# A change to a kernel

A Trainium2 kernel in raw Bass. Each change is traced through the code before it is run; then its result is given, and at the end why.

## The inputs

From the reference program:

~~~python
kernel_name = 'mk_early_fusion_d1_tok_img768_r4_623f56'
~~~

The reference program's inputs, by name, type and shape:

~~~text
x: float32 [32, 3, 112, 112]
txt: float32 [32, 32, 192]
L0_tok_pl_w: float32 [192, 3, 16, 16]
L0_tok_pl_b: float32 [192]
L0_tok_pl_dw: float32 [192, 1, 3, 3]
L0_tok_pl_pw: float32 [192, 192, 1, 1]
L0_tok_pl_pwb: float32 [192]
L0_tok_pg_w1: float32 [192, 768, 1, 1]
L0_tok_pg_b1: float32 [192]
L0_tok_pg_dw: float32 [192, 1, 3, 3]
L0_tok_pg_pw: float32 [192, 192, 1, 1]
L0_tok_pg_pwb: float32 [192]
L0_tok_pg_w2: float32 [192, 192, 1, 1]
L0_tok_pg_b2: float32 [192]
L0_tok_alpha: float32 [1, 192, 1, 1]
L0_tok_f1_dw: float32 [192, 1, 3, 3]
L0_tok_f1_pw: float32 [192, 192, 1, 1]
L0_tok_f1_pwb: float32 [192]
L0_tok_f2_dw: float32 [192, 1, 3, 3]
L0_tok_f2_pw: float32 [192, 192, 1, 1]
L0_tok_f2_pwb: float32 [192]
L0_tok_f3_dw: float32 [192, 1, 3, 3]
L0_tok_f3_pw: float32 [192, 192, 1, 1]
L0_tok_f3_pwb: float32 [192]
L0_tok_ln_g: float32 [192]
L0_tok_ln_b: float32 [192]
L0_tok_cls: float32 [1, 1, 192]
L0_attn_w_norm1: float32 [192]
L0_attn_W_in: float32 [384, 192]
L0_attn_W_gate: float32 [384, 192]
L0_attn_W_xproj: float32 [128, 384]
L0_attn_W_dt: float32 [384, 96]
L0_attn_b_dt: float32 [384]
L0_attn_A_log: float32 [384, 16]
L0_attn_D_skip: float32 [384]
L0_attn_W_out: float32 [192, 384]
L0_attn_w_ffn_norm: float32 [192]
L0_attn_W_up: float32 [512, 192]
L0_attn_W_gate_ffn: float32 [512, 192]
L0_attn_W_down: float32 [192, 512]
L0_ffn_ln1_g: float32 [192]
L0_ffn_ln1_b: float32 [192]
L0_ffn_in_proj_w: float32 [576, 192]
L0_ffn_in_proj_b: float32 [576]
L0_ffn_out_proj_w: float32 [192, 192]
L0_ffn_out_proj_b: float32 [192]
L0_ffn_ln2_g: float32 [192]
L0_ffn_ln2_b: float32 [192]
L0_ffn_router_w: float32 [8, 192]
L0_ffn_router_b: float32 [8]
L0_ffn_w1: float32 [8, 192, 768]
L0_ffn_b1: float32 [8, 768]
L0_ffn_w2: float32 [8, 768, 192]
L0_ffn_b2: float32 [8, 192]
~~~

## The kernel

This version passes the check below. Parts that the changes do not touch are left out, as marked.

~~~python
import itertools
from contextlib import ExitStack
import numpy as np
import concourse.bass as bass
from concourse import mybir
F32 = mybir.dt.float32
BF16 = mybir.dt.bfloat16
I32 = mybir.dt.int32
ALU = mybir.AluOpType
ACT = mybir.ActivationFunctionType
AX = mybir.AxisListType
B = 32
D = 192
HD = D // 2
GRID = 7
PATCHES = GRID * GRID
TXT = 32
S = 1 + PATCHES + TXT
# ... lines 19 to 21 left out
BANK = 512
class Own:
    def __init__(self, eng, sem, base=0):
        self.eng, self.sem, self.base, self.n = eng, sem, base, 0
# ... lines 26 to 29 left out
    def need(self, n):
        self.eng.wait_ge(self.sem, self.base + n)
# ... lines 32 to 37 left out
V_F_DW = 30
V_PL_PWB = 84
V_PG_PWB = 86
V_PG_B2 = 88
V_F1_B = 90
V_F2_B = 92
V_ALPHA = 94
V_NORM1 = 96
V_FFN_NORM = 98
V_LN1_G = 100
V_LN1_B = 102
V_LN2_G = 104
V_LN2_B = 106
V_B_DT = 108
V_DSKIP = 111
V_QB = 114
# ... lines 54 to 60 stand in the diff
    ROW = GRID + 1
    IMG = ROW * ROW
    PADC = IM * IMG
    EDGE = ROW + 1
    ROWS = IM * ROW - 1
    with ExitStack() as ctx:
        def sb(name, shape, dt=F32):
            return ctx.enter_context(nc.sbuf_tensor(name, shape, dt))
        sems = []
        def sem(name):
            sems.append(ctx.enter_context(nc.semaphore(name)))
            return sems[-1]
        wp = sb("wp", [128, 2, 3, D])
        hd = sb("hd", [128, 2, PIX])
        wc = sb("wc", [128, KT, 2 * D])
        pwm = sb("pwm", [128, 3, D])
        wf = sb("wf", [HD, 4, 2, D])
        vec = sb("vec", [128, V_N])
        gate = sb("gate", [HD, 8])
# ... lines 80 to 89 stand in the diff
        TG = sb("TG", [HD, 2, NP])
        R2 = sb("R2", [HD, 2, NP])
        T0 = P1[0:PATCHES].rearrange("p k n -> p (k n)")[:, 0:B * D].rearrange("p (b c) -> p b c", b=B)
        rows = sb("rows", [PATCHES, 3, D])
        st = sb("st", [PATCHES, IM, 6])
        mv = sb("mv", [PATCHES, B, 2])
        ve = sb("ve", [PATCHES, B])
        rs = sb("rs", [PATCHES, B])
        nh = sb("nh", [PATCHES, B])
        psC = ctx.enter_context(nc.psum_tensor("psC", [128, 3, BANK], F32))
# ... lines 100 to 113 stand in the diff
        s_own = sem("a_own_dve"); s_ownp = sem("a_own_pool"); s_owna = sem("a_own_act")
        def padded(p, k, c):
            v = p[:, k, EDGE + c * PADC:EDGE + (c + 1) * PADC]
# ... lines 117 to 142 stand in the diff
        def _(sp):
# ... lines 144 to 149 stand in the diff
                sp.dma_start(xc[:, c % 2], xcol.rearrange("(t p) n -> p t n", p=128)[:, :, c * NP:(c + 1) * NP]
                             ).then_inc(s_x[c % 2], 16)
            sp.dma_start(H[0:1, :, :], cls_row.rearrange("(a n) c -> a n c", a=1)).then_inc(s_cls, 16)
            sp.dma_start(H[1 + PATCHES:S, :, :], txt.rearrange("b t c -> t b c")).then_inc(s_cls, 16)
            for c in range(CH):
                sp.wait_ge(s_t1, c + 1)
                sp.dma_start(H[1:1 + PATCHES, c * IM:(c + 1) * IM, :], T0[:, c * IM:(c + 1) * IM, :]).then_inc(s_out, 16)
            sp.wait_ge(s_out, 16 * CH)
            sp.wait_ge(s_cls, 32)
        @block.tensor
        def _(pe):
            pe.wait_ge(s_wp, 32)
            for ch in range(3):
                for xt in range(2):
                    n = 2 * ch + xt
                    if n >= 3:
                        pe.wait_ge(s_hadv, n - 2)
                    for bt in range(2):
                        mm = pe.matmul(psC[:, n % 3, 0:D], hd[:, bt, xt * 128:(xt + 1) * 128], wp[:, bt, ch, :],
                                       start=bt == 0, stop=bt == 1)
# ... lines 170 to 180 stand in the diff
                mm.then_inc(s_conv, 1)
            def pair(ps, w, d):
                for m in range(2):
                    for k in range(2):
                        mm = pe.matmul(ps[0:HD, m, 0:NP], w[:, k, m * HD:(m + 1) * HD], d(k),
# ... lines 186 to 197 stand in the diff
                    if w > 2:
                        pe.wait_ge(s_r2, w - 2)
                    for m in range(2):
                        pe.matmul(psA[0:HD, m, 0:NP], pwm[:, 0, m * HD:(m + 1) * HD], dense(D1, 0),
                                  start=True, stop=False)
                        mm = pe.matmul(psA[0:HD, m, 0:NP], pwm[0:64, 1, m * HD:(m + 1) * HD], dense(D1, 1)[0:64],
                                       start=False, stop=True)
                    mm.then_inc(s_loc, 1)
                    if w > 1:
                        pe.wait_ge(s_r1, w - 1)
                    for m in range(2):
                        pe.matmul(psB[0:HD, m, 0:NP], pwm[:, 2, m * HD:(m + 1) * HD], dense(D1, 2),
                                  start=True, stop=False)
                        mm = pe.matmul(psB[0:HD, m, 0:NP], pwm[64:128, 1, m * HD:(m + 1) * HD], dense(D1, 1)[64:128],
                                       start=False, stop=True)
                    mm.then_inc(s_g, 1)
                    pe.wait_ge(s_lev, w + 1)
                    pe.wait_ge(s_gev, w + 1)
                    pair(psA, wf[:, 0], lambda k: G2[:, k, :]).then_inc(s_w2, 1)
# ... lines 217 to 247 stand in the diff
        def _(act):
            act.dma_start(wc[:, :, 0:128], w_pl.rearrange("(t p) o -> p t o", p=128)[:, :, 0:128]).then_inc(s_wc, 16)
            act.dma_start(wc[:, :, 128:192], w_pl.rearrange("(t p) o -> p t o", p=128)[:, :, 128:192]).then_inc(s_wc, 16)
            act.dma_start(pwm[:], pw_mix).then_inc(s_small, 16)
# ... lines 252 to 258 stand in the diff
            own.did(act.activation(gate[:, 2:4], gate[:, 0:2], ACT.Copy, bias=0.5, scale=-0.5))
            n = own.did(act.activation(gate[:, 0:2], gate[:, 0:2], ACT.Copy, bias=0.5, scale=0.5))
            own.need(n)
            for k in range(2):
                own.did(act.activation(gate[:, 4 + k:5 + k], vec[0:HD, V_PG_B2 + k:V_PG_B2 + k + 1], ACT.Copy,
                                       scale=gate[:, k:k + 1]))
# ... lines 265 to 270 stand in the diff
                    act.wait_ge(s_pad, 1)
                    act.wait_ge(s_padp, 1)
                for t in range(3):
# ... lines 274 to 301 stand in the diff
                        act.wait_ge(s_h, w)
                        act.wait_ge(s_w2, w)
                    for k in range(2):
                        act.activation(L2[:, k, w, :], psA[0:HD, k, 0:NP], ACT.Identity,
                                       bias=vec[0:HD, V_PL_PWB + k:V_PL_PWB + k + 1])
                        i = act.activation(LS[:, k, :], psA[0:HD, k, 0:NP], ACT.Identity,
                                           bias=gate[:, 6 + k:7 + k], scale=gate[:, 2 + k:3 + k])
                    i.then_inc(s_lev, 1)
                    act.wait_ge(s_g, w + 1)
                    for k in range(2):
                        i = act.activation(G2[:, k, :], psB[0:HD, k, 0:NP], ACT.Gelu,
                                           bias=vec[0:HD, V_PG_PWB + k:V_PG_PWB + k + 1])
                    i.then_inc(s_gev, 1)
                    act.wait_ge(s_w2, w + 1)
                    for k in range(2):
                        i = act.activation(TG[:, k, :], psA[0:HD, k, 0:NP], ACT.Identity,
                                           bias=gate[:, 4 + k:5 + k], scale=gate[:, k:k + 1])
                    i.then_inc(s_tg, 1)
                if 0 <= w - 1 < CH:
                    c = w - 1
                    act.wait_ge(s_f[0], c + 1)
                    for k in range(2):
                        i = act.activation(padded(PF[1], k, c),
                                           psB[0:HD, k, 0:NP].rearrange("p (i r c) -> p i r c", i=IM, r=GRID),
                                           ACT.Relu, bias=vec[0:HD, V_F1_B + k:V_F1_B + k + 1])
                    i.then_inc(s_r1, 1)
                if 0 <= w - 2 < CH:
                    c = w - 2
                    act.wait_ge(s_f[1], c + 1)
                    if c > 0:
                        act.wait_ge(s_lr, c)
                    for k in range(2):
                        i = act.activation(R2[:, k, :], psA[0:HD, k, 0:NP], ACT.Relu,
                                           bias=vec[0:HD, V_F2_B + k:V_F2_B + k + 1])
                    i.then_inc(s_r2, 1)
        @block.vector
        def _(v):
            own = Own(v, s_own)
            v.memset(P1[:], 0.0).then_inc(s_pad, 1)
            for n in range(6):
# ... lines 342 to 353 stand in the diff
                    i = own.did(v.bn_stats(st[:, b % IM, :], T0[:, b, :]))
                own.need(i)
                for b in range(c * IM, (c + 1) * IM):
                    v.bn_aggr(mv[:, b, :], st[:, b % IM, :]).then_inc(s_mv, 1)
            def norm_rows(c):
                v.wait_ge(s_rs, c + 1)
                for b in range(c * IM, (c + 1) * IM):
                    i = own.did(v.tensor_scalar(T0[:, b, :], T0[:, b, :], mv[:, b, 0:1], rs[:, b:b + 1], ALU.subtract, ALU.mult))
                own.need(i)
                t = T0[:, c * IM:(c + 1) * IM, :]
                i = own.did(v.tensor_tensor(t, t, rows[:, 1:2, :].broadcast_to([PATCHES, IM, D]), ALU.mult))
# ... lines 365 to 370 stand in the diff
                    if w > 0:
                        v.wait_ge(s_g, w)
                    dw(v, own, P1, D1, range(3), w, V_DW, s_dw1)
                if 0 <= w - 1 < CH:
                    v.wait_ge(s_h, w)
                    if w > 1:
                        v.wait_ge(s_f[0], w - 1)
                    dw(v, own, PF[0], DF[0], (0,), w - 1, V_F_DW, s_dwf[0])
                if 0 <= w - 4:
                    take_rows(w - 4)
                if 0 <= w - 2 < CH:
                    v.wait_ge(s_r1, w - 1)
                    if w > 2:
                        v.wait_ge(s_f[1], w - 2)
                    dw(v, own, PF[1], DF[1], (0,), w - 2, V_F_DW + 18, s_dwf[1])
                if 0 <= w - 3 < CH:
                    c = w - 3
                    v.wait_ge(s_lr, c + 1)
                    if c > 0:
                        v.wait_ge(s_f[2], c * IM // 2)
# ... lines 391 to 396 stand in the diff
        @block.gpsimd
        def _(g):
            own = Own(g, s_ownp)
            def roots(c):
                g.wait_ge(s_mv, (c + 1) * IM)
                a = slice(c * IM, (c + 1) * IM)
# ... lines 403 to 444 stand in the diff
ROUNDS = B // G
INNER = 384
NI = INNER // 128
STATE = 16
FFN = 512
NF = FFN // 128
EXPERTS = 8
TILES = B * S * 2 // 128 + EXPERTS - 1
RW = 208
CAP = -(-B * S // 128) * 128
BUCKET_ROWS = EXPERTS * CAP + 8 * 128
def row_stats(nc, tag, H, eps2, r1, r12, mv, nh, loads, fills):
    with ExitStack() as ctx:
        def sem(name):
            return ctx.enter_context(nc.semaphore(name))
# ... lines 460 to 466 left out
        def _(v):
            v.memset(nh[:], -0.5).then_inc(s_nh, 1)
            for b in range(B):
                v.bn_stats(st[:, b, :], H[:, b, :]).then_inc(s_st, 1)
# ... lines 471 to 475 left out
        def _(g):
# ... lines 477 to 480 left out
            n = own.did(g.tensor_scalar(r12[:], mv[:, :, 1], 1.0 + eps2, 1e-5 * eps2, ALU.mult, ALU.add))
            own.need(n)
# ... lines 483 to 485 left out
            own.need(n)
# ... lines 487 to 490 left out
def at_least(eng, sem, value):
    if not isinstance(value, int) or value > 0:
        eng.wait_ge(sem, value)
def mamba(nc, H, w_zg, w_x, w_dt, a_log, w_o, w_ug, w_dn, vecs, onehot, eye, b_d, xs):
    with ExitStack() as ctx:
        def sb(name, shape, dt=F32):
            return ctx.enter_context(nc.sbuf_tensor(name, shape, dt))
        def sem(name):
            return ctx.enter_context(nc.semaphore(name))
# ... lines 500 to 503 left out
        A = sb("A", [128, NI, STATE]); vec = sb("b_vec", [128, V_N])
        oh = sb("oh", [HD, 2 * STATE]); sel = sb("sel", [HD, STATE, 128], BF16); ident = sb("b_id", [128, 128])
        nh = sb("b_nh", [S, B]); zero = sb("b_zero", [128, RW])
        s_w = sem("b_w"); s_cst = sem("b_cst"); s_zero = sem("b_zs"); s_zf = sem("b_zf")
        def loads(sp):
            for dst, src in ((wzg, w_zg), (wx, w_x), (wdt, w_dt), (A, a_log), (wo, w_o), (wug, w_ug), (wdn, w_dn),
                             (vec, vecs), (oh, onehot), (ident, eye)):
                sp.dma_start(dst[:], src).then_inc(s_w, 16)
        row_stats(nc, "b", H, 1e-6, r1, r12, mv, nh, loads, lambda g: None)
# ... lines 513 to 529 left out
        s_A = sem("b_A"); s_A2 = sem("b_A2"); s_r1 = sem("b_r1s")
# ... lines 531 to 543 left out
        SIDE_TILES = [("O0", 0, s_x1, 2, 1), ("O1", 0, s_x1, 2, 2), ("RT0", 1, s_hT, 2, 1), ("RT1", 1, s_hT, 2, 2),
                      ("RG0", 1, s_z, 3, 1), ("RI0", 1, s_z, 3, 1), ("RG1", 1, s_z, 3, 2), ("RI1", 1, s_z, 3, 2),
                      ("RG2", 1, s_z, 3, 3), ("RI2", 1, s_z, 3, 3), ("X1", 1, s_R, 1, 1), ("X0", 1, s_dtin, 1, 1),
                      ("PT0", 0, s_hfT, 2, 1), ("PT1", 0, s_hfT, 2, 2), ("D0", 1, s_xd, 3, 1), ("D1", 1, s_xd, 3, 2),
# ... lines 548 to 553 left out
        def program(engine, scan_first, step, pre, post, finish=lambda last: None, side_first=False):
            def turn(i, par, s, last, has_post, has_pre):
                if not side_first:
                    step(i, par, s, last)
                if has_post:
                    post(i - 1, 1 - par, s, None if last else i + 1)
                if has_pre:
                    pre(i + 1, 1 - par, s, i - 1 if has_post else None)
                if side_first:
                    step(i, par, s, last)
# ... lines 564 to 572 left out
            last = ROUNDS - 1
            for s in range(STATE):
                turn(last, 1, s, True, True, False)
            finish(last)
            for s in range(STATE):
                post(last, 1, s, None)
# ... lines 579 to 600 left out
        def _(pe):
            pe.wait_ge(s_w, 160)
            pe.wait_ge(s_cst, 3)
            def free(name, mine, other):
                n = PLACE[name]
                side = SIDE_TILES[n][1]
                for back in range(1, len(SIDE_TILES) // SIDE + 1):
# ... lines 608 to 610 left out
                    if kind == 2 or index is None:
# ... lines 612 to 617 left out
            def turn(src, names, done, mine, other):
                for k in range(2):
                    free(names[k], mine, other)
                    for q in range(G):
                        mm = pe.transpose(ps[0:HD, bank(names[k]), q * S:(q + 1) * S], src[:, q, k * HD:(k + 1) * HD],
# ... lines 623 to 712 left out
        def _(act):
# ... lines 714 to 716 left out
            act.activation(f2(A[:]), f2(A[:]), ACT.Copy, scale=-1.0).then_inc(s_A, 1)
# ... lines 718 to 722 left out
            def softplus_in(j, m):
                act.wait_ge(s_dtp, j * 3 + (m + 1))
                act.activation(rl[:, m, :], ps[:, bank(f"D{m}"), 0:N], ACT.Relu, bias=vec[:, V_B_DT + m:V_B_DT + m + 1])
                act.activation(ax[:, m, :], ps[:, bank(f"D{m}"), 0:N], ACT.Abs, bias=vec[:, V_B_DT + m:V_B_DT + m + 1]).then_inc(s_xd, 1)
            def pre(j, par, s, other):
                if s == 0:
                    if isinstance(j, int) and j < 2:
                        act.wait_ge(s_r1, j + 1)
# ... lines 731 to 734 left out
                if s == 2:
                    for k in range(2):
                        act.wait_ge(s_tr, j * 2 + (k + 1))
                        act.activation(hT[:, k, :], ps[0:HD, bank(f"RT{k}"), 0:N], ACT.Identity, bias=0.0,
                                       scale=vec[0:HD, V_NORM1 + k:V_NORM1 + k + 1]).then_inc(s_hT, 1)
                if s in (3, 4, 5):
                    m = s - 3
                    act.wait_ge(s_gt, j * 3 + (m + 1))
                    act.activation(sg[:, m, :], ps[:, bank(f"RG{m}"), 0:N], ACT.Tanh, scale=0.5).then_inc(s_sg, 1)
                if s == 6:
                    act.wait_ge(s_xp[1], j + 1)
                    at_least(act, s_bd, j * 16)
                    act.activation(Bs[:], ps[0:STATE, bank("X1"), 0:N], ACT.Copy).then_inc(s_Bs, 1)
                    act.activation(P3[:, par, :], ps[0:HD, bank("X1"), 0:N], ACT.Copy).then_inc(s_hi, 1)
                    act.wait_ge(s_xp[0], j + 1)
                    act.activation(dtin[:], ps[0:HD, bank("X0"), 0:N], ACT.Copy).then_inc(s_dtin, 1)
                if s == 7:
                    act.wait_ge(s_R, j + 1)
                    act.activation(P3[32:64, par, :], R[32:64, :], ACT.Copy)
                    act.activation(Pm[:], R[0:32, :], ACT.Copy).then_inc(s_mid, 1)
# ... lines 755 to 757 left out
                if s == 9:
                    softplus_in(j, 2)
                    act.wait_ge(s_xd, j * 3 + 3)
                    act.activation(f2(u[:]), f2(ax[:]), ACT.Exp, scale=-1.0).then_inc(s_u, 1)
                if s == 10:
                    act.wait_ge(s_u, j + 1)
                    act.activation(f2(ax[:]), f2(u[:]), ACT.Copy, bias=1.0).then_inc(s_w1, 1)
                    act.activation(f2(lnw[:]), f2(u[:]), ACT.Ln, bias=1.0)
                    act.wait_ge(s_w1, j + 1)
                    act.activation(f2(ax[:]), f2(ax[:]), ACT.Copy, bias=-1.0).then_inc(s_c1, 1)
                if s == 12:
                    if other is not None:
                        act.wait_ge(s_x1, other * 2 + 2)
                    for q in range(G):
                        h_, b = rows_of(j, q)
                        act.activation(xl[:, par, q, :], h_, ACT.Identity, bias=nb1[:, b], scale=r1[:, b]).then_inc(s_xl, 1)
            def post(p, par, s, other):
                if s in (3, 4):
# ... lines 776 to 779 left out
                    if h == 1:
                        act.wait_ge(s_sq, p * G + G)
                        act.activation(ms[:], ss[:], ACT.Copy, bias=1e-6, scale=1.0 / D).then_inc(s_ms, 1)
# ... lines 783 to 787 left out
                if s == 7:
                    for k in range(2):
                        act.wait_ge(s_tr2, p * 2 + (k + 1))
                        act.activation(hfT[:, k, :], ps[0:HD, bank(f"PT{k}"), 0:N], ACT.Identity, bias=0.0,
                                       scale=vec[0:HD, V_FFN_NORM + k:V_FFN_NORM + k + 1]).then_inc(s_hfT, 1)
                if s in (10, 11, 12, 13):
                    m = s - 10
                    act.wait_ge(s_g, p * 4 + (m + 1))
                    act.activation(th[:, m % 2, :], ps[:, bank(f"G{m}"), 0:N], ACT.Tanh, scale=0.5).then_inc(s_th, 1)
# ... lines 797 to 815 left out
        def _(v):
# ... lines 817 to 820 left out
            v.tensor_scalar(wzg[:, :, 0, :], wzg[:, :, 0, :], 0.5, None, ALU.mult).then_inc(s_cst, 1)
            v.sem_inc(s_H, 2)
            def pre(j, par, s, other):
                if s in (3, 4, 5):
# ... lines 825 to 827 left out
                    v.scalar_tensor_tensor(z[:, par, m * N:(m + 1) * N], sg[:, m, :], 1.0, ps[:, bank(f"RI{m}"), 0:N],
                                           ALU.add, ALU.mult).then_inc(s_z, 1)
# ... lines 830 to 839 left out
            def post(p, par, s, other):
# ... lines 841 to 846 left out
                if s in (10, 11, 12, 13):
                    m = s - 10
                    v.wait_ge(s_th, p * 4 + (m + 1))
                    v.scalar_tensor_tensor(th[:, m % 2, :], th[:, m % 2, :], 1.0, ps[:, bank(f"G{m}"), 0:N], ALU.add, ALU.mult).then_inc(s_tv, 1)
                    v.wait_ge(s_tv, p * 4 + (m + 1))
                    v.wait_ge(s_up, p * 4 + (m + 1))
                    v.scalar_tensor_tensor(av[:, m, :], th[:, m % 2, :], 0.5, ps[:, bank(f"U{m}"), 0:N], ALU.mult, ALU.mult).then_inc(s_av, 1)
# ... lines 854 to 859 left out
            def scan(i, t):
                for h in range(2):
# ... lines 862 to 866 left out
                    v.tensor_tensor_scan(f2(hs[:, t % LONG])[:, c], ps[:, BANK_A + h, 0:HALF], f2(Bx[:, t % RING])[:, c],
                                         0.0, ALU.mult, ALU.add).then_inc(s_scan, 1)
            def first():
                scan(0, 0)
            def step(i, par, s, last):
                v.wait_ge(s_scan, 2 * (i * STATE + s) + 2)
                v.wait_ge(s_pc, i * STATE + (s + 1))
                v.tensor_tensor(hs[:, s % LONG], hs[:, s % LONG],
                                ps[:, BANK_C + s % 2, 0:N].rearrange("p (a n) -> p a n", a=1).broadcast_to([128, NI, N]),
                                ALU.mult).then_inc(s_hc, 1)
# ... lines 877 to 880 left out
            program(v, first, step, pre, post, lambda last: drain(last, 1))
            v.wait_ge(s_H, 2 * ROUNDS + 2)
        @block.gpsimd
        def _(g):
# ... lines 885 to 889 left out
            for a, first_cols in ((slice(0, 2 * G), True), (slice(2 * G, B), False)):
# ... lines 891 to 896 left out
                g.tensor_tensor(nb1[:, a], r1[:, a], negm[:, a], ALU.mult).then_inc(s_r1, 1)
            def pre(j, par, s, other):
# ... lines 899 to 908 left out
                if s == 11:
                    g.wait_ge(s_dt, j + 1)
                    g.tensor_tensor(f2(dtz[:, par]), f2(dt[:, par]), z[:, par, :], ALU.mult).then_inc(s_dtz, 1)
# ... lines 912 to 921 left out
            def inputs(i, par, t):
# ... lines 923 to 928 left out
                g.tensor_tensor(Bx[:, t % RING], dtz[:, p],
                                Bb[:, p, t % STATE, :].rearrange("p (a n) -> p a n", a=1).broadcast_to([128, NI, N]),
                                ALU.mult).then_inc(s_bx, 1)
# ... lines 932 to 944 left out
def attention(nc, H, out, xs, W1, W2, te, to, ident, vec, w_qk, w_v, w_ao, w_r, rows_c, vecs, eye, cst, w1d, w2d):
    with ExitStack() as ctx:
        def sb(name, shape, dt=F32):
            return ctx.enter_context(nc.sbuf_tensor(name, shape, dt))
        def sem(name):
            return ctx.enter_context(nc.semaphore(name))
# ... lines 951 to 959 left out
        def loads(sp):
            for dst, src in ((wqk, w_qk), (wv, w_v), (wao, w_ao), (vec, vecs), (ident, eye), (wr, w_r), (cs, cst)):
                sp.dma_start(dst[:], src).then_inc(s_w, 16)
# ... lines 963 to 988 left out
        s_r1 = sem("c_r1s"); s_x = sem("c_xs"); s_xb = sem("c_xb"); s_x3 = sem("c_x3"); s_add = sem("c_add"); s_mg = sem("c_mgs"); s_rr = sem("c_rrs"); s_xn = sem("c_xn")
# ... lines 990 to 995 left out
        SIDE_TILES = [("RT0", FRONT, s_x2T, 2, 1), ("RT1", FRONT, s_x2T, 2, 2), ("Q0", FRONT, s_qT, 3, 1), ("Q1", FRONT, s_qT, 3, 2),
# ... lines 997 to 1029 left out
        def _(sp):
# ... lines 1031 to 1034 left out
            for p in range(ROUNDS):
                sp.wait_ge(s_add, p + 1)
                sp.dma_start(rows_out[:, p * G:(p + 1) * G, :], H[:, p * G:(p + 1) * G, :]).then_inc(s_H0, 16)
# ... lines 1038 to 1040 left out
        def _(pe):
# ... lines 1042 to 1044 left out
            def free(name, i):
                n = PLACE[name]
                for k in range(n - 2, n - 2 - len(SIDE_TILES), -2):
                    _, off, s_free, per, at = SIDE_TILES[k]
# ... lines 1049 to 1151 left out
        def _(act):
            act.wait_ge(s_w, 128)
            act.wait_ge(s_cst, 4)
            act.activation(qb[:], vec[:, V_QB:V_QB + 3], ACT.Copy, scale=0.25).then_inc(s_qb, 1)
            act.wait_ge(s_qb, 1)
            def front(j, par, q):
                if q == 0:
                    for k in range(2):
                        act.wait_ge(s_tr, j * 2 + (k + 1))
                        act.activation(x2T[:, k, :], ps[0:HD, bank(f"RT{k}"), 0:N], ACT.Identity,
                                       bias=vec[0:HD, V_LN1_B + k:V_LN1_B + k + 1],
                                       scale=vec[0:HD, V_LN1_G + k:V_LN1_G + k + 1]).then_inc(s_x2T, 1)
                if q == 1:
                    for m_ in range(3):
                        act.wait_ge(s_q, j * 3 + (m_ + 1))
                        act.activation(qT[:, par, m_, :], ps[:, bank(f"Q{m_}"), 0:N], ACT.Identity, bias=qb[:, m_:m_ + 1],
                                       scale=0.25).then_inc(s_qT, 1)
# ... lines 1169 to 1175 left out
            def route(i, par, q):
                if q == 1 and is_round(i - 2):
                    for k in range(2):
                        act.wait_ge(s_nt, (i - 2) * 2 + (k + 1))
                        act.activation(xnT[:, k, :], ps[0:HD, bank(f"NT{k}"), 0:N], ACT.Identity,
                                       bias=vec[0:HD, V_LN2_B + k:V_LN2_B + k + 1],
                                       scale=vec[0:HD, V_LN2_G + k:V_LN2_G + k + 1]).then_inc(s_xnT, 1)
# ... lines 1183 to 1185 left out
            def step(i, par, q):
                if behind(i, q, 3):
                    r, c = behind(i, q, 3)
                    act.wait_ge(s_at, r * G + (c + 1))
                    act.activation(aoT[:, c % 2].rearrange("p k s -> p (k s)"), ps[0:HD, HEAD_OUT + c % 2, 256:256 + 2 * S],
                                   ACT.Copy).then_inc(s_aoT, 1)
                if behind(i, q, 1):
                    r, c = behind(i, q, 1)
                    act.wait_ge(s_pt, r * G + (c + 1))
                    act.activation(flat(PT[:, c % 2, 0:6, :]), ps[0:S, FLIP, 0:6 * S], ACT.Copy).then_inc(s_PTa, 1)
# ... lines 1196 to 1200 left out
        def _(v):
# ... lines 1202 to 1221 left out
            def step(i, par, q):
# ... lines 1223 to 1235 left out
                if behind(i, q, 2):
# ... lines 1237 to 1241 left out
                    v.tensor_tensor(ao[:, c % 2], o[:, :, 0:DH], rc[:, c % 2].rearrange("p (h a) -> p h a", a=1).broadcast_to([S, HEADS, DH]),
                                    ALU.mult).then_inc(s_ao, 1)
# ... lines 1244 to 1255 left out
                if behind(i, q, 2):
                    r, c = behind(i, q, 2)
                    h_, m_, b = rows_of(r, c)
                    if isinstance(r, int) and r == 0 and c == 0:
                        v.wait_ge(s_r1, 1)
                    v.tensor_scalar(x[:, c % 2, :], h_, m_, r1[:, b], ALU.subtract, ALU.mult).then_inc(s_x, 1)
# ... lines 1262 to 1276 left out
            def col(a):
# ... lines 1278 to 1401 left out
def experts(nc, out, W1, W2, te, to, ident, vec, xs, b2d):
    with ExitStack() as ctx:
        def sb(name, shape, dt=F32):
            return ctx.enter_context(nc.sbuf_tensor(name, shape, dt))
        def sem(name):
            return ctx.enter_context(nc.semaphore(name))
# ... lines 1408 to 1412 left out
        s_cst = sem("e_cst"); s_tx = sem("e_tx"); s_xT = sem("e_xT"); s_h = sem("e_h"); s_ge = sem("e_ge"); s_cp = sem("e_cp")
# ... lines 1414 to 1445 left out
        def _(pe):
# ... lines 1447 to 1456 left out
            def up(j, p, e):
                pe.wait_ge(s_xT, j + 1)
                at_least(pe, s_ge, j - 1)
                for h in range(2):
                    for k in range(2):
                        c_ = slice(0, HD + k)
# ... lines 1463 to 1465 left out
                mm.then_inc(s_h, 1)
# ... lines 1467 to 1501 left out
        def _(act):
            act.dma_start(b2[:], b2d.rearrange("(a e) d -> a e d", a=1).broadcast_to([128, EXPERTS, D])).then_inc(s_b2, 16)
            act.wait_ge(s_cst, 1)
            def affine(j, p):
                act.wait_ge(s_tx, j + 1)
                for k in range(2):
                    a = act.activation(xT[0:HD, p, k, :], ps[0:HD, 0, k * 128:(k + 1) * 128], ACT.Identity,
                                       bias=vec[0:HD, V_LN2_B + k:V_LN2_B + k + 1], scale=vec[0:HD, V_LN2_G + k:V_LN2_G + k + 1])
                a.then_inc(s_xT, 1)
            def hidden(j, p):
                act.wait_ge(s_h, j + 1)
# ... lines 1513 to 1524 left out
        def _(v):
# ... lines 1526 to 1533 left out
            def step(j, p4):
# ... lines 1535 to 1543 left out
                if is_tile(j - 1):
# ... lines 1545 to 1550 left out
                    v.tensor_tensor(dest[:, 1 - p:2 - p], tail[:, t, EXPERTS:EXPERTS + 1], vec[:, V_ROW:V_ROW + 1], ALU.max)
                    v.wait_ge(s_yb, j)
                    v.tensor_scalar(yt[:, 1 - p, :], yb[:, 1 - p, :], tail[:, t, bass.ds(e_out, 1)], None, ALU.mult).then_inc(s_yt, 1)
# ... lines 1554 to 1566 left out
def _halves(a):
    import numpy as np
    a = np.asarray(a).reshape(192, -1)
    out = np.zeros((128, 2 * a.shape[1]), a.dtype)
    out[0:96, 0:a.shape[1]] = a[0:96]
    out[0:96, a.shape[1]:] = a[96:192]
# ... lines 1573 to 1577 left out
def _haar():
# ... lines 1579 to 1581 left out
    for level in range(4):
        pair = (bands >> (2 * (3 - level))) & 3
        wide, high = pair >> 1, pair & 1
        row, col = (pixels // 16 >> level) & 1, (pixels % 16 >> level) & 1
        odd = odd + high[:, None] * row[None, :] + wide[:, None] * col[None, :]
    return np.where(odd % 2 == 1, -0.0625, 0.0625).astype(np.float32)
def _heads(a):
    import numpy as np
    a = np.asarray(a).reshape(12, 16, -1)
    out = np.zeros((12, 32, a.shape[2]), a.dtype)
    out[:, 0:16] = a
    return out.reshape(384, -1)
def _layout(x):
# ... lines 1595 to 1598 left out
    a["xcol"] = t["x"].reshape(32, 3, 7, 16, 7, 16).transpose(1, 3, 5, 0, 2, 4).reshape(768, 1568)
    a["w_pl"] = t["tok_pl_w"].reshape(192, 768).T
    a["w_pg"] = t["tok_pg_w1"].reshape(192, 256, 3).transpose(1, 2, 0)
    a["had"] = _haar()
    a["pw_mix"] = _mixed(t["tok_pl_pw"].reshape(192, 192).T, t["tok_pg_pw"].reshape(192, 192).T)
    a["w96"] = np.stack([t[n].reshape(192, 192).T.reshape(2, 96, 192)
# ... lines 1605 to 1612 left out
    a["vecs"] = np.concatenate(cols, axis=1)
    a["pwb_row"], a["lng_row"], a["lnb_row"] = t["tok_f3_pwb"], t["tok_ln_g"], t["tok_ln_b"]
    a["cls_row"] = np.broadcast_to(t["tok_cls"].reshape(1, 192), (32, 192))
    a["txt"] = t["txt"]
    rows = lambda w, p: w.T.reshape(-1, p, w.shape[0]).transpose(1, 0, 2)
# ... lines 1618 to 1625 left out
    a["onehot"] = np.tile(np.eye(32, dtype=f32), (3, 1))
    a["eye"] = np.eye(128, dtype=f32)
# ... lines 1628 to 1635 left out
    a["w2d"] = t["ffn_w2"].reshape(8, 6, 128, 192).transpose(2, 1, 0, 3)
    a["b2d"] = t["ffn_b2"]
    s = 82
    before = np.triu(np.ones((s, s), f32), 1)
    keep = np.ones((8, 5), f32)
    keep[:, 0] = 0
    wide = lambda v: np.broadcast_to(v.reshape(1, -1), (s, v.size))
    token = 128 + np.arange(32)[None, :] * s + np.arange(s)[:, None]
    a["cst"] = np.concatenate([before, np.ones((s, s), f32), wide(np.arange(8, dtype=f32)), wide(np.arange(8, dtype=f32) * CAP),
                               wide(keep), token.astype(f32), wide(np.arange(49, dtype=f32))], axis=1)
    return {k: np.ascontiguousarray(v) for k, v in a.items()}
def program(nc, io):
    xs = nc.dram_tensor("buckets", (BUCKET_ROWS, RW), F32, kind="Internal").ap()
# ... lines 1649 to 1655 stand in the diff
              nc.sbuf_tensor("te", [1, TILES + 1], I32) as te, nc.sbuf_tensor("to", [1, TILES + 1], I32) as to,
              nc.sbuf_tensor("m_id", [128, 128], F32) as ident, nc.sbuf_tensor("m_vec", [128, V_N], F32) as vec):
            attention(nc, H, io["out"], xs, W1, W2, te, to, ident, vec, io["w_qk"], io["w_v"], io["w_ao"], io["w_r"],
                      io["rows_c"], io["vecs"], io["eye"], io["cst"], io["w1d"], io["w2d"])
            experts(nc, io["out"], W1, W2, te, to, ident, vec, xs, io["b2d"])
def kernel(**inputs):
    import concourse.bacc as _bacc
    from concourse.bass_utils import run_bass_kernel_spmd as _run
    nc = _bacc.Bacc("TRN2", target_bir_lowering=False, num_devices=1)
    arrays = _layout(inputs)
    io = {name: nc.dram_tensor(f"in_{name}", a.shape, mybir.dt.from_np(a.dtype), kind="ExternalInput").ap()
          for name, a in arrays.items()}
    io["out"] = nc.dram_tensor("out_0", (128 + B * S, D), F32, kind="ExternalOutput").ap()
    program(nc, io)
    r = _run(nc, [{f"in_{name}": a for name, a in arrays.items()}], core_ids=[0])
    return r.results[0]["out_0"][128:].reshape(B, S, D)
~~~

## The check

Each version is built for the chip and then run in the instruction-level simulator with its race detector on. The run must end, and the outputs must be finite and agree with the reference within bounds. A version can fail by a data race, a semaphore race, a deadlock, NaN or inf, wrong values, a read of memory that it has not written, or a refusal by the build. The simulator fills memory that was never written with NaN and refuses most reads of bytes that still belong to an earlier tile.

## Change 1, to the kernel above

~~~diff
--- before.py
+++ after.py
@@ -54,7 +54,7 @@
 V_KB = 117
 V_ROW = 120
 V_N = 121
-def tokenizer(nc, H, xcol, w_pl, w_pg, had, pw_mix, w96, vecs, pwb_row, lng_row, lnb_row, cls_row, txt):
+def tokenizer(nc, H, xcol, w_pl, w_pg, had, pw_mix, w96, vecs, pwb_row, lng_row, lnb_row, cls_row, txt, eye):
     CH = 4
     IM = B // CH
     NP = IM * PATCHES
@@ -80,10 +80,12 @@
         xc = sb("xc", [128, 2, KT, NP])
         P1 = sb("P1", [128, 3, CH * PADC + 2 * EDGE])
         PF = [sb(f"PF{k}", [HD, 2, CH * PADC + 2 * EDGE]) for k in range(3)]
-        D1 = sb("D1", [128, 3, IM * ROW, GRID])
-        DF = [sb(f"DF{k}", [HD, 2, IM * ROW, GRID]) for k in range(3)]
-        PRODUCTS = 14
-        prod = sb("prod", [HD, PRODUCTS, ROWS, GRID])
+        D1 = sb("D1", [128, 3, IM * ROW, ROW])
+        DF = [sb(f"DF{k}", [HD, 1, IM * ROW, ROW]) for k in range(3)]
+        ident = sb("a_id", [128, 128])
+        diag = sb("diag", [HD, 3, 9, HD])
+        DG = [sb(f"DG{k}", [HD, NP]) for k in range(3)]
+        D7 = sb("D7", [HD, IM * ROW, GRID])
         L2 = sb("L2", [HD, 2, CH, NP])
         LS = sb("LS", [HD, 2, NP])
         G2 = sb("G2", [HD, 2, NP])
@@ -100,14 +102,14 @@
         psA = ctx.enter_context(nc.psum_tensor("psA", [128, 2, BANK], F32))
         psB = ctx.enter_context(nc.psum_tensor("psB", [128, 2, BANK], F32))
         psF = ctx.enter_context(nc.psum_tensor("psF", [128, BANK], F32))
-        f3_bank = [psC[0:PATCHES, 0, 0:2 * D], psC[0:PATCHES, 1, 0:2 * D], psC[0:PATCHES, 2, 0:2 * D], psF[0:PATCHES, 0:2 * D]]
+        f3_bank = [psC[0:PATCHES, n, 0:2 * D] for n in range(3)]
         s_wp = sem("a_wp"); s_small = sem("a_small"); s_wc = sem("a_wc"); s_x = [sem("a_x0"), sem("a_x1")]
         s_pad = sem("a_pad"); s_had = sem("a_had"); s_hadv = sem("a_hadv"); s_rows = sem("a_rows")
         s_conv = sem("a_conv"); s_gelu = sem("a_gelu"); s_dw1 = sem("a_dw1")
         s_loc = sem("a_loc"); s_g = sem("a_g"); s_lev = sem("a_lev"); s_gev = sem("a_gev")
         s_w2 = sem("a_w2"); s_tg = sem("a_tg"); s_h = sem("a_h")
         s_dwf = [sem(f"a_dwf{k}") for k in range(3)]
-        s_prod = sem("a_prod"); s_sum = sem("a_sum")
+        s_dia = sem("a_dia"); s_diag = sem("a_diag"); s_dg = [sem(f"a_dg{k}") for k in range(3)]
         s_f = [sem(f"a_f{k}") for k in range(3)]
         s_r1 = sem("a_r1"); s_r2 = sem("a_r2"); s_lr = sem("a_lr"); s_t0 = sem("a_t0")
         s_mv = sem("a_mv"); s_rs = sem("a_rs"); s_t1 = sem("a_t1"); s_padp = sem("a_padp"); s_nh = sem("a_nh"); s_out = sem("a_out"); s_cls = sem("a_cls")
@@ -117,26 +119,35 @@
             return v.rearrange("p (i r c) -> p i r c", i=IM, r=ROW)[:, :, 0:GRID, 0:GRID]
         def tap(p, k, c, t):
             off = EDGE + c * PADC + (t // 3 - 1) * ROW + t % 3 - 1
-            v = p[:, k, off:off + ROWS * ROW]
-            return v.rearrange("p (r c) -> p r c", c=ROW)[:, :, 0:GRID]
+            return p[:, k, off:off + ROWS * ROW]
+        def dots(a):
+            return a[:, 0:ROWS * ROW - 1]
+        def grid_tap(p, k, c, t):
+            off = EDGE + c * PADC + (t // 3 - 1) * ROW + t % 3 - 1
+            return p[:, k, off:off + PADC].rearrange("p (i r c) -> p i r c", i=IM, r=ROW)[:, :, 0:GRID, 0:GRID]
         def dense(d, k):
-            return d[:, k].rearrange("p (i r) c -> p i (r c)", r=ROW)[:, :, 0:PATCHES]
+            return d[:, k].rearrange("p (i r) c -> p i r c", r=ROW)[:, :, 0:GRID, 0:GRID]
         def dw(eng, own, src, dst, tiles, c, col, done):
             last = {}
             for t in range(9):
                 for k in tiles:
-                    out, w = dst[:, k, 0:ROWS, :], vec[0:src.shape[0], col + 9 * k + t:col + 9 * k + t + 1]
-                    if t == 0:
-                        i = eng.tensor_scalar(out, tap(src, k, c, t), w, None, ALU.mult)
+                    out, w = dst[:, k, 0:ROWS, :].rearrange("p r c -> p (r c)"), vec[0:src.shape[0], col + 9 * k + t:col + 9 * k + t + 1]
+                    if t == 8 and dst is DF[2]:
+                        own.need(last[k])
+                        wide = (a.rearrange("p (r c) -> p r c", c=ROW)[:, :, 0:GRID] for a in (tap(src, k, c, t), out))
+                        i = eng.scalar_tensor_tensor(D7[:, 0:ROWS, :], next(wide), w, next(wide), ALU.mult, ALU.add)
+                    elif t == 0:
+                        i = eng.tensor_scalar(dots(out), dots(tap(src, k, c, t)), w, None, ALU.mult)
                     else:
                         own.need(last[k])
-                        i = eng.scalar_tensor_tensor(out, tap(src, k, c, t), w, out, ALU.mult, ALU.add)
+                        i = eng.scalar_tensor_tensor(dots(out), dots(tap(src, k, c, t)), w, dots(out), ALU.mult, ALU.add)
                     last[k] = own.did(i)
             own.need(own.n)
             eng.sem_inc(done, 1)
         def tiles_before(w, k):
             return sum(0 <= w_ - k_ - 1 < CH for w_ in range(w + 1) for k_ in range(3) if (w_, k_) < (w, k))
         WAVES = CH + 3
+        tile_at = [(k, w - k - 1) for w in range(WAVES) for k in range(3) if 0 <= w - k - 1 < CH]
         ctx.callback(retire, nc, sems)
         block = ctx.enter_context(nc.Block())
         @block.sync
@@ -144,6 +155,7 @@
             sp.dma_start(wp[:], w_pg.rearrange("(t p) c o -> p t c o", p=128)).then_inc(s_wp, 16)
             sp.dma_start(hd[:], had.rearrange("(t p) x -> p t x", p=128)).then_inc(s_wp, 16)
             sp.dma_start(vec[:], vecs).then_inc(s_small, 16)
+            sp.dma_start(ident[:], eye).then_inc(s_small, 16)
             for c in range(CH):
                 if c >= 2:
                     sp.wait_ge(s_conv, c - 1)
@@ -170,11 +182,24 @@
                     mm.then_inc(s_had, 1)
             pe.wait_ge(s_hadv, 6)
             pe.wait_ge(s_wc, 32)
+            def weigh(k, w):
+                c = w - k - 1
+                if not 0 <= c < CH:
+                    return
+                pe.wait_ge((s_h, s_r1, s_lr)[k], c + 1)
+                n = tiles_before(w, k)
+                if n > 0:
+                    k_, c_ = tile_at[n - 1]
+                    pe.wait_ge(s_dg[k_], c_ + 1)
+                for t in range(9):
+                    mm = pe.matmul(psF[0:HD, 0:NP], diag[:, k, t, :], grid_tap(PF[k], 1, c, t), start=t == 0, stop=t == 8)
+                mm.then_inc(s_dia, 1)
             def conv(c):
                 pe.wait_ge(s_x[c % 2], 16 * (c // 2 + 1))
                 if c >= 1:
                     pe.wait_ge(s_gelu, c)
                 for t in range(3):
+                    weigh(t, c - 1)
                     for k in range(KT):
                         mm = pe.matmul(psC[:, t, 0:NP], wc[:, k, t * 128:(t + 1) * 128], xc[:, c % 2, k, :],
                                        start=k == 0, stop=k == KT - 1)
@@ -186,12 +211,16 @@
                                        start=k == 0, stop=k == 1)
                 return mm
             conv(0)
+            pe.wait_ge(s_diag, 27)
             for w in range(WAVES):
                 if w + 1 < CH:
                     conv(w + 1)
+                else:
+                    for k in range(3):
+                        weigh(k, w)
                 if w < CH:
                     if w == 0:
-                        pe.wait_ge(s_small, 16 * 3)
+                        pe.wait_ge(s_small, 64)
                     pe.wait_ge(s_dw1, w + 1)
                     if w > 0:
                         pe.wait_ge(s_tg, w)
@@ -217,31 +246,33 @@
                 if 0 <= w - 1 < CH:
                     c = w - 1
                     pe.wait_ge(s_dwf[0], c + 1)
-                    pe.wait_ge(s_sum, 8 * (tiles_before(w, 0) + 1))
+                    pe.wait_ge(s_dg[0], c + 1)
                     pe.wait_ge(s_gev, min(w + 1, CH))
                     if c > 0:
                         pe.wait_ge(s_r1, c)
-                    pair(psB, wf[:, 1], lambda k: dense(DF[0], k)).then_inc(s_f[0], 1)
+                    pair(psB, wf[:, 1], lambda k: DG[0][:] if k else dense(DF[0], 0)).then_inc(s_f[0], 1)
                 if 0 <= w - 2 < CH:
                     c = w - 2
                     pe.wait_ge(s_dwf[1], c + 1)
-                    pe.wait_ge(s_sum, 8 * (tiles_before(w, 1) + 1))
+                    pe.wait_ge(s_dg[1], c + 1)
                     pe.wait_ge(s_tg, min(w + 1, CH))
                     if c > 0:
                         pe.wait_ge(s_r2, c)
-                    pair(psA, wf[:, 2], lambda k: dense(DF[1], k)).then_inc(s_f[1], 1)
+                    pair(psA, wf[:, 2], lambda k: DG[1][:] if k else dense(DF[1], 0)).then_inc(s_f[1], 1)
                 if 0 <= w - 3 < CH:
                     c = w - 3
                     pe.wait_ge(s_dwf[2], c + 1)
-                    pe.wait_ge(s_sum, 8 * (tiles_before(w, 2) + 1))
+                    pe.wait_ge(s_dg[2], c + 1)
                     if c == 0:
                         pe.wait_ge(s_gelu, CH)
                     for n in range(c * IM // 2, (c + 1) * IM // 2):
-                        if n >= 4:
-                            pe.wait_ge(s_t0, n - 3)
+                        if n >= 3:
+                            pe.wait_ge(s_t0, n - 2)
                         for j in range(2):
                             for k in range(2):
-                                mm = pe.matmul(f3_bank[n % 4][:, j * D:(j + 1) * D], dense(DF[2], k)[:, 2 * n + j - c * IM, :],
+                                i_ = 2 * n + j - c * IM
+                                mm = pe.matmul(f3_bank[n % 3][:, j * D:(j + 1) * D],
+                                               DG[2][:, i_ * PATCHES:(i_ + 1) * PATCHES] if k else D7[:].rearrange("p (i r) c -> p i (r c)", r=ROW)[:, i_, 0:PATCHES],
                                                wf[:, 3, k, :], start=k == 0, stop=k == 1)
                         mm.then_inc(s_f[2], 1)
         @block.scalar
@@ -252,7 +283,7 @@
             act.dma_start(wf[:], w96).then_inc(s_small, 16)
             for k, row in enumerate((pwb_row, lng_row, lnb_row)):
                 act.dma_start(rows[:, k, :], row.rearrange("(a c) -> a c", a=1).broadcast_to([PATCHES, D])).then_inc(s_rows, 16)
-            act.wait_ge(s_small, 48)
+            act.wait_ge(s_small, 64)
             own = Own(act, s_owna)
             n = own.did(act.activation(gate[:, 0:2], vec[0:HD, V_ALPHA:V_ALPHA + 2], ACT.Tanh))
             own.need(n)
@@ -265,6 +296,10 @@
                 n = own.did(act.activation(gate[:, 6 + k:7 + k], vec[0:HD, V_PL_PWB + k:V_PL_PWB + k + 1], ACT.Copy,
                                            scale=gate[:, 2 + k:3 + k]))
             own.need(n)
+            def spread(k):
+                for t in range(9):
+                    col = V_F_DW + 18 * k + 9 + t
+                    act.activation(diag[:, k, t, :], ident[0:HD, 0:HD], ACT.Copy, scale=vec[0:HD, col:col + 1]).then_inc(s_diag, 1)
             def gelu(c):
                 act.wait_ge(s_conv, c + 1)
                 if c == 0:
@@ -274,28 +309,22 @@
                     i = act.activation(padded(P1, t, c), psC[:, t, 0:NP].rearrange("p (i r c) -> p i r c", i=IM, r=GRID),
                                        ACT.Gelu, bias=vec[:, V_CONV_B + t:V_CONV_B + t + 1])
                 i.then_inc(s_gelu, 1)
-            def weigh(k, w):
-                c, n = w - k - 1, tiles_before(w, k)
-                for t in range(9):
-                    q = 9 * n + t
-                    if q >= PRODUCTS:
-                        n_, t_ = divmod(q - PRODUCTS, 9)
-                        act.wait_ge(s_sum, 8 * n_ + max(t_, 1))
-                    col = V_F_DW + 18 * k + 9 + t
-                    act.activation(prod[:, q % PRODUCTS], tap(PF[k], 1, c, t), ACT.Copy, scale=vec[0:HD, col:col + 1]).then_inc(s_prod, 1)
+            def weighed(k, w):
+                c = w - k - 1
+                if not 0 <= c < CH:
+                    return
+                act.wait_ge(s_dia, tiles_before(w, k) + 1)
+                if c > 0:
+                    act.wait_ge(s_f[k], c * (IM // 2 if k == 2 else 1))
+                act.activation(DG[k][:], psF[0:HD, 0:NP], ACT.Copy).then_inc(s_dg[k], 1)
             gelu(0)
+            for k in range(3):
+                spread(k)
             for w in range(WAVES):
+                for k in range(3):
+                    weighed(k, w)
                 if w + 1 < CH:
                     gelu(w + 1)
-                if 0 <= w - 1 < CH:
-                    act.wait_ge(s_h, w)
-                    weigh(0, w)
-                if 0 <= w - 2 < CH:
-                    act.wait_ge(s_r1, w - 1)
-                    weigh(1, w)
-                if 0 <= w - 3 < CH:
-                    act.wait_ge(s_lr, w - 2)
-                    weigh(2, w)
                 if w < CH:
                     act.wait_ge(s_loc, w + 1)
                     if w > 0:
@@ -342,12 +371,12 @@
                 v.wait_ge(s_had, n + 1)
                 v.tensor_copy(wc[:, n, 256:384], psC[:, n % 3, 0:128])
                 v.tensor_copy(wc[:, n, 192:256], psC[:, n % 3, 128:192]).then_inc(s_hadv, 1)
-            v.wait_ge(s_small, 48)
+            v.wait_ge(s_small, 64)
             v.wait_ge(s_rows, 48)
             def take_rows(c):
                 for n in range(c * IM // 2, (c + 1) * IM // 2):
                     v.wait_ge(s_f[2], n + 1)
-                    v.tensor_tensor(T0[:, 2 * n:2 * n + 2, :], f3_bank[n % 4].rearrange("p (j c) -> p j c", j=2),
+                    v.tensor_tensor(T0[:, 2 * n:2 * n + 2, :], f3_bank[n % 3].rearrange("p (j c) -> p j c", j=2),
                                     rows[:, 0:1, :].broadcast_to([PATCHES, 2, D]), ALU.add).then_inc(s_t0, 1)
                 v.wait_ge(s_t0, (c + 1) * IM // 2)
                 for b in range(c * IM, (c + 1) * IM):
@@ -365,6 +394,7 @@
                 own.need(i)
                 v.tensor_tensor(t, t, rows[:, 2:3, :].broadcast_to([PATCHES, IM, D]), ALU.add).then_inc(s_t1, 1)
             v.memset(nh[:], -0.5).then_inc(s_nh, 1)
+            v.wait_ge(s_padp, 1)
             for w in range(WAVES):
                 if w < CH:
                     v.wait_ge(s_gelu, w + 1)
@@ -391,6 +421,19 @@
                     dw(v, own, PF[2], DF[2], (0,), c, V_F_DW + 36, s_dwf[2])
                 if 0 <= w - 5:
                     norm_rows(w - 5)
+                if w < CH:
+                    v.wait_ge(s_tg, w + 1)
+                    for k in range(2):
+                        i = v.tensor_tensor(padded(PF[0], k, w), LS[:, k, :].rearrange("p (i r c) -> p i r c", i=IM, r=GRID),
+                                            TG[:, k, :].rearrange("p (i r c) -> p i r c", i=IM, r=GRID), ALU.add)
+                    i.then_inc(s_h, 1)
+                if 0 <= w - 2 < CH:
+                    c = w - 2
+                    v.wait_ge(s_r2, c + 1)
+                    for k in range(2):
+                        i = v.tensor_tensor(padded(PF[2], k, c), L2[:, k, c, :].rearrange("p (i r c) -> p i r c", i=IM, r=GRID),
+                                            R2[:, k, :].rearrange("p (i r c) -> p i r c", i=IM, r=GRID), ALU.add)
+                    i.then_inc(s_lr, 1)
             take_rows(CH - 1)
             norm_rows(CH - 2)
             norm_rows(CH - 1)
@@ -403,42 +446,15 @@
                 n = own.did(g.tensor_scalar(ve[:, a], mv[:, a, 1], 1e-5, None, ALU.add))
                 own.need(n)
                 g.tensor_tensor(rs[:, a], ve[:, a], nh[:, a], ALU.pow).then_inc(s_rs, 1)
-            def add_up(k, w):
-                n = tiles_before(w, k)
-                out = DF[k][:, 1, 0:ROWS, :]
-                for t in range(1, 9):
-                    if t > 1:
-                        g.wait_ge(s_sum, 8 * n + t - 1)
-                    g.wait_ge(s_prod, 9 * n + t + 1)
-                    a = prod[:, 9 * n % PRODUCTS] if t == 1 else out
-                    g.tensor_tensor(out, a, prod[:, (9 * n + t) % PRODUCTS], ALU.add).then_inc(s_sum, 1)
             for p in PF:
                 i = g.memset(p[:], 0.0)
             i.then_inc(s_padp, 1)
             g.wait_ge(s_padp, 1)
-            g.wait_ge(s_small, 48)
+            g.wait_ge(s_small, 64)
             g.wait_ge(s_nh, 1)
             for w in range(WAVES):
-                for k in range(3):
-                    if 0 <= w - k - 1 < CH:
-                        if w - k - 1 > 0:
-                            g.wait_ge(s_f[k], (w - k - 1) * (IM // 2 if k == 2 else 1))
-                        add_up(k, w)
                 if 0 <= w - 4:
                     roots(w - 4)
-                if w < CH:
-                    g.wait_ge(s_tg, w + 1)
-                    for k in range(2):
-                        i = g.tensor_tensor(padded(PF[0], k, w), LS[:, k, :].rearrange("p (i r c) -> p i r c", i=IM, r=GRID),
-                                            TG[:, k, :].rearrange("p (i r c) -> p i r c", i=IM, r=GRID), ALU.add)
-                    i.then_inc(s_h, 1)
-                if 0 <= w - 2 < CH:
-                    c = w - 2
-                    g.wait_ge(s_r2, c + 1)
-                    for k in range(2):
-                        i = g.tensor_tensor(padded(PF[2], k, c), L2[:, k, c, :].rearrange("p (i r c) -> p i r c", i=IM, r=GRID),
-                                            R2[:, k, :].rearrange("p (i r c) -> p i r c", i=IM, r=GRID), ALU.add)
-                    i.then_inc(s_lr, 1)
             roots(CH - 1)
 G = 4
 N = G * S
@@ -1649,7 +1665,7 @@
     b_d = nc.dram_tensor("b_rows", (2, STATE, N), F32, kind="Internal").ap()
     with nc.sbuf_tensor("H", [S, B, D], F32) as H:
         tokenizer(nc, H, io["xcol"], io["w_pl"], io["w_pg"], io["had"], io["pw_mix"], io["w96"], io["vecs"],
-                  io["pwb_row"], io["lng_row"], io["lnb_row"], io["cls_row"], io["txt"])
+                  io["pwb_row"], io["lng_row"], io["lnb_row"], io["cls_row"], io["txt"], io["eye"])
         mamba(nc, H, io["w_zg"], io["w_x"], io["w_dt"], io["a_log"], io["w_o"], io["w_ug"], io["w_dn"], io["vecs"],
               io["onehot"], io["eye"], b_d, xs)
         with (nc.sbuf_tensor("W1", [HD + 1, 2, EXPERTS, DFF], F32) as W1, nc.sbuf_tensor("W2", [128, KF, EXPERTS, D], F32) as W2,
~~~

### Trace

Step 1. Hunks in order.
- The signature gains `eye`.
- SBUF: D1 and DF rows widen to ROW, DF keeps one half, `ident`, `diag`, `DG`, `D7` arrive, `prod` goes.
- `f3_bank` becomes three psC banks. `s_prod`/`s_sum` become `s_dia`, `s_diag`, `s_dg`.
- `tap` is flat, `dots` drops one element, `grid_tap` and `dense` are 4-D, and `dw` writes its last DF[2] tap to D7.
- SP loads ident on `s_small`; all waits go to 64.
- PE gains `weigh` (9 matmuls into psF). The pairs read DG, and f3 rotates over 3 banks.
- ACT gains `spread` and `weighed`, and loses its products.
- DVE takes the `s_h` and `s_lr` additions and a wait on `s_padp`. Pool loses them and `add_up`.
- The call passes `io["eye"]`.

Step 2. Sizes. GRID 7, ROW 8, IMG 64, IM 8, PADC 512, EDGE 9, ROWS 63, NP 392. Per partition: diag 10368 bytes, ident 512, DG 4704, D7 1792, D1 +768, DF −4608, prod −24696. SBUF use falls by about 11 KB. PSUM stays at 3+2+2+1 = 8 banks, and 392 fp32 is 1568 bytes, inside the 2 KiB bank the Trainium skill allows one matmul output (PSUM page).

Step 3. Does a flat tap leave its chunk or touch live data? t=0 starts 9 before the chunk: elements 503..511 of the previous chunk are row 62 column 7 and row 63, both padding, which `padded` never writes. t=8 starts at +9, and `dots` spans 503, so the last is 9+502 = 511. With 504 it would reach 512, the next chunk's first pixel; `a[:, 0:ROWS * ROW - 1]` closes that. For c=3 the slice ends at 1554+504 = 2058, and `grid_tap` at 2066, equal to the width 4*512+18. `grid_tap`'s last element is 62*8+6+9 = 511.

Step 4. Is everything read from D1, DF and D7 written? `dense` reads at most row 62, column 6 = element 502; `dots` writes 0..502. The D7 instruction reads DF[2] as 63 rows of 7, again up to 502, and writes 63 full rows of D7. f3 takes rows 8i..8i+6, at most 62. The generator yields the tap first and the accumulator second, matching `in0, scalar, in1`. `dst is DF[2]` holds only for the PF[2] call. `own.need(last[k])` precedes each accumulate, so the same-engine read after write is ordered.

Step 5. Who writes ident, diag and the paddings? `s_small` gets vec and ident from SP, pwm and wf from ACT: 4*16 = 64, and PE, ACT, DVE and Pool all wait 64, the full total. `spread` runs after ACT's wait and increments 27 times; PE has `pe.wait_ge(s_diag, 27)` before the loop. conv(0) calls weigh(t,−1) and conv(1) weigh(t,0), with c negative, so both return. Pool's memset of PF raises `s_padp`; DVE now waits on it before writing PF[0] and PF[2], and ACT waits in gelu(0). PE reaches PF behind `s_h`, `s_r1` or `s_lr`, each raised by an engine that waited.

Step 6. Is the new product right and legal? lhsT[p,m] = I[p,m]*w[p], so the matmul gives w[m]*PF[m,n], summed over nine taps with start on t=0 and stop on t=8. Zeros multiply only finite data, since PF is cleared. Operands start at partition 0, moving data has three free dims and 392 columns, and output goes to PSUM. ACT reads PSUM and writes SBUF. Group order in psF: each tile waits for the preceding copy through `tile_at[n - 1]`.

Step 7. psF and DG counts by hand. Tiles: (0,0) at w=1; (0,1),(1,0) at w=2; (0,2),(1,1),(2,0) at w=3; (0,3),(1,2),(2,1) at w=4; (1,3),(2,2) at w=5; (2,3) at w=6. weigh(0,3): n=3, the predecessor is (1,0), wait `s_dg[1]`≥1. ACT's weighed(0,3) waits `s_dia`≥4. PE and ACT visit tiles in the same order. DG reuse: weighed(2,4) has c=1 and waits `s_f[2]`≥4, all f3 reads of chunk 0. D7 reuse has the same wait on DVE, `v.wait_ge(s_f[2], c * IM // 2)`.

Step 8. Three f3 banks: does PE block on something behind itself? In wave 3, n=3 waits `s_t0`≥1, from take_rows(0), which DVE runs in wave 4. DVE must first finish wave 3: `s_tg`≥4 (PE's level work of wave 3), `s_r2`≥2 (ACT after `s_f[1]`≥2). PE issues both before f3. DVE wave 4 then needs `s_h`≥4, its own, and `s_f[0]`≥3, also before f3. So n=0 is taken and n=3 proceeds. Wave 4: n=7 waits `s_t0`≥5 from DVE wave 5, whose entry needs `s_r2`≥3, from `s_f[1]`≥3, ahead of f3. Wave 5: n=11 waits 9, DVE wave 6, where take_rows(2) precedes the `s_f[2]`≥12 wait. n=15 waits 13, in the trailing take_rows(3). Bank reuse itself: n and n−3 share a bank, and count n−2 covers index n−3.

Step 9. Moving the additions to DVE: is there a cycle? Wave 0: DVE does dw of chunk 0, then waits `s_tg`≥1; PE and ACT need only `s_dw1`≥1 for that. Middle, w=2: ACT's weighed(0,2) needs weigh(0,2), which needs `s_h`≥2 from the end of DVE wave 1, which needs `s_tg`≥2 from ACT wave 1. weigh(1,2) needs `s_r1`≥1, ACT wave 1. At w=3, weigh(2,3) needs `s_lr`≥1, end of DVE wave 2, from `s_r2`≥1 in ACT wave 2. Then gelu(w+1) follows weighed, and conv(w+1) needs only gelu(w) and these tiles. Last: w=6, weigh(2,6) needs `s_lr`≥4 from DVE wave 5, from `s_r2`≥4 in ACT wave 5. ACT's weighed(2,5) needs `s_f[2]`≥8, which DVE wave 5 releases without ACT wave 5. No edge points forward.

Step 10. Write-after-read on LS, TG and R2. ACT waits `s_h`≥w before LS, and TG follows on the same queue; R2 waits `s_lr`≥c. L2 is read behind `s_r2`, later on ACT's strict FIFO. T0 aliases P1: take_rows(0) in DVE wave 4 follows the last P1 dw, closed by `own.need(own.n)`, and the last gelu was observed through `s_gelu`≥4. Pool keeps only `roots`, fed by `s_mv`; no wait on the removed semaphores remains in printed code.

Step 11. Weighing. No fault found. The riskiest new arrangement is the three-bank f3 rotation blocking PE until DVE's next wave; `pe.wait_ge(s_t0, n - 2)` with take_rows placed before dw of PF[2] resolves it. The psF handover is closed by `pe.wait_ge(s_dg[k_], c_ + 1)`. The forecast is a pass, with residual doubt on builder rules for the 4-D moving operand.

Verdict before the run: it passes the check (chance of passing: 88 in 100).

### Result

The version passed the check. It also gave the right result on a Trainium2 chip.

## Why change 1 passed

A near version failed with a data race:

~~~text
RaceCondition: Single-core race (core 0)
WRITE(P1) without proper synchronization with prior op READ(P1) which is DVE instruction #39, but this WRITE is only synchronized with DVE instructions through #13.
Prior Instruction I-767 : DVE TensorScalarPtr wait:S[a_own_dve]>=22 out=[dt.float32@D1_set:[[1536, 128], [1, 504]]] in=[dt.float32@P1_set+18:[[6198, 128], [1, 504]], dt.float32@vec_set+11:[[121, 128], [1, 1]], dt.float32@D1_set:[[1536, 128], [1, 504]]] op0=AluOpType.mult reverse0=False op1=AluOpType.add reverse1=False apply_transpose=False is_tensor_scalar_addr=False is_scalar_tensor_tensor=True is_tensor_tensor_scan=False negate_second_output=False  update:S[a_own_dve]++1
[cut]
~~~

From that version to this one:

~~~diff
--- before.py
+++ after.py
@@ -121,4 +121,6 @@
             off = EDGE + c * PADC + (t // 3 - 1) * ROW + t % 3 - 1
             return p[:, k, off:off + ROWS * ROW]
+        def dots(a):
+            return a[:, 0:ROWS * ROW - 1]
         def grid_tap(p, k, c, t):
             off = EDGE + c * PADC + (t // 3 - 1) * ROW + t % 3 - 1
@@ -136,8 +138,8 @@
                         i = eng.scalar_tensor_tensor(D7[:, 0:ROWS, :], next(wide), w, next(wide), ALU.mult, ALU.add)
                     elif t == 0:
-                        i = eng.tensor_scalar(out, tap(src, k, c, t), w, None, ALU.mult)
+                        i = eng.tensor_scalar(dots(out), dots(tap(src, k, c, t)), w, None, ALU.mult)
                     else:
                         own.need(last[k])
-                        i = eng.scalar_tensor_tensor(out, tap(src, k, c, t), w, out, ALU.mult, ALU.add)
+                        i = eng.scalar_tensor_tensor(dots(out), dots(tap(src, k, c, t)), w, dots(out), ALU.mult, ALU.add)
                     last[k] = own.did(i)
             own.need(own.n)
@@ -405,4 +407,6 @@
                         v.wait_ge(s_f[0], w - 1)
                     dw(v, own, PF[0], DF[0], (0,), w - 1, V_F_DW, s_dwf[0])
+                if 0 <= w - 4:
+                    take_rows(w - 4)
                 if 0 <= w - 2 < CH:
                     v.wait_ge(s_r1, w - 1)
@@ -416,6 +420,4 @@
                         v.wait_ge(s_f[2], c * IM // 2)
                     dw(v, own, PF[2], DF[2], (0,), c, V_F_DW + 36, s_dwf[2])
-                if 0 <= w - 4:
-                    take_rows(w - 4)
                 if 0 <= w - 5:
                     norm_rows(w - 5)
~~~

The delicate place is the end of a flat depthwise tap. `tap` gives ROWS * ROW = 504 contiguous elements, including the padding column. For t=8 and c=0 the offset is 9+8+1 = 18, so 504 elements run through 521. That is EDGE + PADC, the first pixel of chunk 1, which `padded(P1, t, 1)` lets gelu(1) write. ACT's printed waits for gelu(1) do not hold it behind DVE's dw of chunk 0.

`return a[:, 0:ROWS * ROW - 1]` stops the read at 520, a padding cell that `padded` never writes. The dropped result, element 503, is row 62 column 7, which `dense` and the D7 tap never read.

The near version lacks `dots`. Its message shows I-767 reading `P1_set+18` with `[1, 504]`, and a WRITE(P1) synchronized only through DVE #13 while the read is #39. The writer is not named; gelu(1) is likely. The value at 521 reached only the unread column, so the fault was order, not arithmetic. The rule, that an unordered overlapping read and write is a race, comes from the message; the extent comes from the code.

The near version also put `take_rows(w - 4)` after the PF[2] dw. By the code, with three f3 banks, `s_f[2]`≥4 and `s_t0`≥1 would then wait on each other (not run). Here `take_rows` comes first.

The trace in hindsight. The forecast was right. Step 3 decided it: its 511 against 512 is exactly the near version's overlap (chunk-relative 512 is absolute 521). Step 8 traced the f3 rotation, including `take_rows` ahead of the `s_f[2]` wait; its counts recompute.

Three wordings are false. Step 9: "conv(w+1) needs only gelu(w) and these tiles"; it also waits `s_x[c % 2]`, whose reload follows `s_conv` of an earlier chunk, so no cycle arises. Step 9 also closes with "No edge points forward"; by step 8 PE's wave 3 waits for `s_t0`≥1 from DVE's wave 4, so some edges do point forward, but none of them closes a cycle. Step 10: "Pool keeps only `roots`"; it also keeps the PF memsets that raise `s_padp`, as step 5 says.

The pass settles the stated doubt on the 4-D moving operand for the builder, and the chip run gave the right result.

To carry over. When a depthwise tap over padded rows is flattened into one contiguous run, compute the last element of the furthest tap and check that it stays short of the next chunk's first pixel, which another engine may be writing, even if the result computed from it is never used.
